# A change to a kernel

A Trainium2 kernel in raw Bass. Each change is traced through the code before it is run; then its result is given, and at the end why.

## The inputs

From the reference program:

~~~python
kernel_name = 'mk_dlrm_tower_d1_rec_r8_8b0d45'
~~~

The reference program's inputs, by name, type and shape:

~~~text
dense_ctx: float32 [2048, 16]
ids: int32 [2048, 39]
tbl_0: float32 [12500, 64]
tbl_1: float32 [125000, 64]
tbl_2: float32 [1000, 64]
tbl_3: float32 [1250, 64]
tbl_4: float32 [125000, 64]
tbl_5: float32 [1000, 64]
tbl_6: float32 [125000, 64]
tbl_7: float32 [1000, 64]
tbl_8: float32 [1000, 64]
tbl_9: float32 [1250, 64]
tbl_10: float32 [1250, 64]
tbl_11: float32 [12500, 64]
tbl_12: float32 [1000, 64]
tbl_13: float32 [12500, 64]
tbl_14: float32 [1000, 64]
tbl_15: float32 [1250, 64]
tbl_16: float32 [1250, 64]
tbl_17: float32 [1250, 64]
tbl_18: float32 [1250, 64]
tbl_19: float32 [1000, 64]
tbl_20: float32 [1000, 64]
tbl_21: float32 [12500, 64]
tbl_22: float32 [1000, 64]
tbl_23: float32 [1000, 64]
tbl_24: float32 [1250, 64]
tbl_25: float32 [12500, 64]
tbl_26: float32 [12500, 64]
tbl_27: float32 [1250, 64]
tbl_28: float32 [1000, 64]
tbl_29: float32 [1000, 64]
tbl_30: float32 [1000, 64]
tbl_31: float32 [12500, 64]
tbl_32: float32 [1000, 64]
tbl_33: float32 [1250, 64]
tbl_34: float32 [1250, 64]
tbl_35: float32 [1000, 64]
tbl_36: float32 [1250, 64]
tbl_37: float32 [1000, 64]
tbl_38: float32 [1000, 64]
W_top1: float32 [272, 512]
b_top1: float32 [512]
W_top2: float32 [512, 256]
b_top2: float32 [256]
W_top3: float32 [256, 1]
L0_rec_p_weight: float32 [4096, 256]
~~~

## The kernel

This version passes the check below.

~~~python
import concourse.bass as bass
from concourse import mybir
from contextlib import ExitStack
BATCH = 2048
EMB = 64
OUTER = 256
HID1 = 512
HID2 = 256
DENSE = 16
P = 128
TILES = BATCH // P
CHUNK_TILES = 4
CHUNKS = TILES // CHUNK_TILES
CB = CHUNK_TILES * P
GATHER_SLOTS = 8
ROWS_P = 125
SMALL_J, MID_J = 8, 10
N_SMALL, N_MID = 16, 4
N_HOT = N_SMALL + N_MID
N_FIRST = 12
SEGMENTS = [(0, N_FIRST, SMALL_J), (N_FIRST, N_SMALL - N_FIRST, SMALL_J), (N_SMALL, N_MID, MID_J)]
BUILT = [0, N_FIRST * SMALL_J, N_SMALL * SMALL_J]
J = [SMALL_J] * N_SMALL + [MID_J] * N_MID
START = [sum(J[:n]) for n in range(N_HOT)]
KT = sum(J)
SLOTS = 4
NARROW = 2
ROTS = EMB // 2
TURN = ROTS // 2
PAIR_TILES = ROTS // 2
PRODS = 3
SPAN = TURN + PAIR_TILES + P
def split_tables(rows):
    small = [f for f, r in enumerate(rows) if r == SMALL_J * ROWS_P][:N_SMALL]
    mid = [f for f, r in enumerate(rows) if r == MID_J * ROWS_P][:N_MID]
    hot = small + mid
    return hot, [f for f in range(len(rows)) if f not in hot]
def tower(nc, dense_t, ids, ids_hot, tables, w1, b1, w2, b2, w3, pair_a, pair_b, eye, turns, row_of, out):
    fp32, bf16, fp16, i32 = mybir.dt.float32, mybir.dt.bfloat16, mybir.dt.float16, mybir.dt.int32
    fp32r = mybir.dt.float32r
    ALU = mybir.AluOpType
    ACT = mybir.ActivationFunctionType
    AX = mybir.AxisListType
    FIELDS = len(tables)
    hot, cold = split_tables([t.shape[0] for t in tables])
    COLD = len(cold)
    FLAT = N_HOT * BATCH // P
    ids_rows = nc.dram_tensor("ids_rows", (N_HOT, BATCH), fp16)
    with ExitStack() as ctx:
        def sb(name, shape, dt):
            return ctx.enter_context(nc.sbuf_tensor(name, shape, dt))
        def ps(name, shape):
            return ctx.enter_context(nc.psum_tensor(name, shape, fp32))
        def sem(name):
            return ctx.enter_context(nc.semaphore(name))
        index = sb("index", [P, GATHER_SLOTS, FIELDS], i32)
        gathered = sb("gathered", [P, GATHER_SLOTS, COLD, EMB], fp32)
        cold_sum = sb("cold_sum", [P, TILES, EMB], fp32)
        ids_raw = sb("ids_raw", [P, FLAT], i32)
        ids_h = sb("ids_h", [P, FLAT], fp16)
        ids_bc = sb("ids_bc", [P, 2, BATCH], fp16)
        eye_sb = sb("eye_sb", [P, P], fp32)
        turn_sb = sb("turn_sb", [P, SPAN + 2 * P], fp32)
        turn_r = sb("turn_r", [P, SPAN + 2 * P], fp32r)
        row_sb = sb("row_sb", [P, SMALL_J + MID_J], fp32)
        stage = sb("stage", [P, 2, MID_J * EMB], fp32)
        halves = sb("halves", [P, 2, MID_J, 2 * EMB], fp32r)
        onehot = sb("onehot", [P, SLOTS, BATCH], fp32r)
        narrow = sb("narrow", [P, NARROW, BATCH], bf16)
        wa = sb("wa", [P, PAIR_TILES + 1, OUTER], fp32)
        late = sb("late", [P, (PAIR_TILES + 1) * OUTER], fp32)
        wb = late[:, :].rearrange("p (k o) -> p k o", k=PAIR_TILES + 1)
        z_sb = late[:, 0:2 * CB].rearrange("p (m b) -> p m b", m=2)
        h1_sb = late[:, 2 * CB:6 * CB].rearrange("p (m b) -> p m b", m=4)
        h2_sb = late[:, 6 * CB:8 * CB].rearrange("p (m b) -> p m b", m=2)
        w_last = sb("w_last", [P, OUTER], fp32r)
        w1_sb = sb("w1_sb", [P, OUTER // P, HID1], fp32)
        w1d_raw = sb("w1d_raw", [DENSE, HID1], fp32)
        w1d_parts = sb("w1d_parts", [DENSE, 2, HID1], fp32r)
        w1d_four = sb("w1d_four", [4 * DENSE, HID1], fp32)
        w1d_sb = sb("w1d_sb", [4 * DENSE, HID1], fp32r)
        w2_sb = sb("w2_sb", [P, HID1 // P, HID2], fp32)
        w3_sb = sb("w3_sb", [P, HID2 // P], fp32)
        b1_sb = sb("b1_sb", [P, HID1 // P], fp32)
        b2_sb = sb("b2_sb", [P, HID2 // P], fp32)
        dense_raw = sb("dense_raw", [4 * DENSE, BATCH], fp32)
        dense_sb = sb("dense_sb", [4 * DENSE, BATCH], fp32r)
        acc_sb = sb("acc_sb", [P, CB], fp32)
        s_rep = sb("s_rep", [P, CB], fp32)
        s_parts = sb("s_parts", [P, CB], fp32r)
        prod = sb("prod", [P, PRODS, CB], fp32)
        prod_last = sb("prod_last", [P, CB], fp32r)
        y_sb = sb("y_sb", [1, BATCH], fp32)
        acc_ps = ps("acc_ps", [P, CHUNKS, CB])
        rot_ps = ps("rot_ps", [P, 2, CB])
        z_ps = ps("z_ps", [P, 2, CB])
        index_landed = [sem(f"index_landed{i}") for i in range(GATHER_SLOTS)]
        ids_landed = sem("ids_landed")
        ids_cast = sem("ids_cast")
        ids_stored = sem("ids_stored")
        ids_bc_landed = [sem(f"ids_bc_landed{i}") for i in range(2)]
        row_landed = sem("row_landed")
        const_landed = sem("const_landed")
        table_landed = [sem(f"table_landed{i}") for i in range(2)]
        pair_w_landed = sem("pair_w_landed")
        dense_landed = sem("dense_landed")
        weight_landed = sem("weight_landed")
        tile_landed = [sem(f"tile_landed{i}") for i in range(GATHER_SLOTS)]
        tiles_begun = sem("tiles_begun")
        slot_free = sem("slot_free")
        high_ready = sem("high_ready")
        low_ready = sem("low_ready")
        direct_ready = sem("direct_ready")
        narrow_ready = sem("narrow_ready")
        wide_ready = sem("wide_ready")
        hot_free = sem("hot_free")
        cold_added = sem("cold_added")
        acc_copied = sem("acc_copied")
        fold_done = sem("fold_done")
        rep_copied = sem("rep_copied")
        s_high_ready = sem("s_high_ready")
        s_parts_ready = sem("s_parts_ready")
        pair_w_ready = sem("pair_w_ready")
        w_last_high = sem("w_last_high")
        dense_high = sem("dense_high")
        w1d_ready = sem("w1d_ready")
        dense_ready = sem("dense_ready")
        w1d_placed = sem("w1d_placed")
        w1d_copied = sem("w1d_copied")
        turns_ready = sem("turns_ready")
        rot_done = sem("rot_done")
        prod_ready = sem("prod_ready")
        last_high = sem("last_high")
        prod_used = sem("prod_used")
        z_copied = sem("z_copied")
        h1_done = sem("h1_done")
        h1_ready = sem("h1_ready")
        h2_done = sem("h2_done")
        h2_ready = sem("h2_ready")
        y_done = sem("y_done")
        y_copied = sem("y_copied")
        out_landed = sem("out_landed")
        STEPS = PAIR_TILES + 1
        block = ctx.enter_context(nc.Block())
        def next_rows(g):
            return SEGMENTS[g + 1][2] if g + 1 < len(SEGMENTS) else None
        @block.sync
        def _(sp):
            ids_tiles = ids.rearrange("(t p) f -> p t f", p=P)
            def load_table(n):
                sp.dma_start(stage[0:ROWS_P, n % 2, 0:J[n] * EMB],
                             tables[hot[n]].rearrange("(p j) e -> p (j e)", j=J[n])).then_inc(table_landed[n % 2], 16)
            def load_ids(n):
                sp.dma_start(ids_bc[:, n % 2, :], bass.AP(ids_rows, n * BATCH, [[0, P], [1, BATCH]]))\
                    .then_inc(ids_bc_landed[n % 2], 16)
            def next_indices(begin, end):
                for t in range(begin, end):
                    sp.wait_ge(tile_landed[t % GATHER_SLOTS], t // GATHER_SLOTS * 16 * COLD)
                    sp.dma_start(index[:, t % GATHER_SLOTS, :], ids_tiles[:, t, :])\
                        .then_inc(index_landed[t % GATHER_SLOTS], 16)
            sp.dma_start(ids_raw[:, :], bass.AP(ids_hot.tensor, 0, [[FLAT, P], [1, FLAT]])).then_inc(ids_landed, 16)
            sp.dma_start(index[:, 0, :], ids_tiles[:, 0, :]).then_inc(index_landed[0], 16)
            load_table(0)
            sp.dma_start(row_sb[:, :], row_of).then_inc(row_landed, 16)
            load_table(1)
            sp.wait_ge(ids_cast, 1)
            sp.dma_start(bass.AP(ids_rows, 0, [[FLAT, P], [1, FLAT]]), ids_h[:, :]).then_inc(ids_stored, 16)
            sp.wait_ge(ids_stored, 16)
            load_ids(0)
            load_ids(1)
            for u in range(1, GATHER_SLOTS):
                sp.dma_start(index[:, u, :], ids_tiles[:, u, :]).then_inc(index_landed[u], 16)
            for n in range(2, N_HOT):
                sp.wait_ge(low_ready, n - 1)
                load_table(n)
                sp.wait_ge(narrow_ready, START[n - 1] // 2)
                load_ids(n)
                if n == 4:
                    sp.dma_start(eye_sb[:, :], eye).then_inc(const_landed, 16)
                    sp.dma_start(turn_sb[:, :], turns).then_inc(const_landed, 16)
                    sp.dma_start(wa[:, :, :], pair_a).then_inc(pair_w_landed, 16)
                if n == 6:
                    sp.dma_start(wb[0:EMB, 0, :], pair_b[0:EMB, 0, :]).then_inc(pair_w_landed, 16)
                    sp.dma_start(wb[:, 1:, :], pair_b[:, 1:, :]).then_inc(pair_w_landed, 16)
                if n == 8:
                    for i in range(4):
                        sp.dma_start(dense_raw[i * DENSE:(i + 1) * DENSE, :], dense_t).then_inc(dense_landed, 16)
                    sp.dma_start(w1d_raw[:, :], w1[OUTER:OUTER + DENSE, :]).then_inc(dense_landed, 16)
                    sp.dma_start(w1_sb[:, :, :], w1[0:OUTER, :].rearrange("(k p) m -> p k m", p=P))\
                        .then_inc(weight_landed, 16)
                    sp.dma_start(w2_sb[:, :, :], w2.rearrange("(k p) m -> p k m", p=P)).then_inc(weight_landed, 16)
                    with nc.allow_non_contiguous_dma(reason="a few hundred single elements"):
                        sp.dma_start(w3_sb[:, :], w3.rearrange("(k p) o -> p (k o)", p=P)).then_inc(weight_landed, 16)
                        sp.dma_start(b1_sb[:, :], b1.rearrange("(k p) -> p k", p=P)).then_inc(weight_landed, 16)
                        sp.dma_start(b2_sb[:, :], b2.rearrange("(k p) -> p k", p=P)).then_inc(weight_landed, 16)
                if n == N_SMALL - 1:
                    next_indices(GATHER_SLOTS, GATHER_SLOTS + CHUNK_TILES)
            sp.wait_ge(w1d_ready, 2)
            for i in range(4):
                sp.dma_start(w1d_four[i * DENSE:(i + 1) * DENSE, :], w1d_parts[:, i % 2, :].bitcast(fp32))\
                    .then_inc(w1d_placed, 16)
            next_indices(GATHER_SLOTS + CHUNK_TILES, TILES)
            sp.wait_ge(y_copied, CHUNKS)
            sp.dma_start(out.rearrange("b o -> o b"), y_sb[:, :]).then_inc(out_landed, 16)
            sp.wait_ge(out_landed, 16)
        @block.gpsimd
        def _(pool):
            with pool.Fori(0, TILES // GATHER_SLOTS) as turn:
                for u in range(GATHER_SLOTS):
                    pool.wait_ge(index_landed[u], (turn + 1) * 16)
                    pool.wait_ge(slot_free, turn * GATHER_SLOTS + u + 1)
                    pool.sem_inc(tiles_begun, 1)
                    for g, f in enumerate(cold):
                        nc.gpsimd.indirect_dma_start(
                            out=gathered[:, u, g, :], out_offset=None, in_=tables[f],
                            in_offset=bass.IndirectOffsetOnAxis(ap=index[:, u, f:f + 1], axis=0),
                        ).then_inc(tile_landed[u], 16)
        def rows_of(h, j):
            return (stage[0:ROWS_P, h, 0:j * EMB].rearrange("p (j e) -> p j e", e=EMB),
                    halves[0:ROWS_P, h, 0:j, 0:EMB], halves[0:ROWS_P, h, 0:j, EMB:2 * EMB])
        @block.scalar
        def _(act):
            act.sem_inc(wide_ready, NARROW)
            def high(h, j):
                rows, hi, _ = rows_of(h, j)
                nc.scalar.activation(hi, rows, ACT.Copy).then_inc(high_ready, 1)
            def pair(g, m, behind):
                first, _, j_count = SEGMENTS[g]
                for h in range(2):
                    for j in range(j_count):
                        q = h * j_count + j
                        if j == j_count // 2 and (h == 0 or behind):
                            act.wait_ge(table_landed[1 - h], m * 16 + (first // 2 + 1 + h) * 16)
                            act.wait_ge(hot_free, m * (2 * j_count) + (BUILT[g] + h * j_count + SLOTS))
                            high(1 - h, behind if h else j_count)
                        if j % 2:
                            act.wait_ge(narrow_ready, m * j_count + (BUILT[g] // 2 + q // 2 + 1))
                            act.wait_ge(hot_free, m * (2 * j_count) + (BUILT[g] + q + 1))
                            nc.scalar.activation(onehot[0:ROWS_P, q % SLOTS, :], narrow[0:ROWS_P, q // 2 % NARROW, :],
                                                 ACT.Copy).then_inc(wide_ready, 1)
            act.wait_ge(table_landed[0], 16)
            high(0, J[0])
            for g, (_, n, j) in enumerate(SEGMENTS):
                with act.Fori(0, n // 2 - 1) as m:
                    pair(g, m, j)
                pair(g, n // 2 - 1, next_rows(g))
            act.wait_ge(weight_landed, 16 * 5)
            def relu(layer, sb_out, bank, bias, done, ready, count):
                act.wait_ge(done, count)
                nc.scalar.activation(sb_out, bank, ACT.Relu, bias=bias).then_inc(ready, 1)
            def hidden2(c, m):
                relu(2, h2_sb[:, m, :], z_ps[:, m, :], b2_sb[:, m:m + 1], h2_done, h2_ready, 2 * c + m + 1)
            def output(c):
                act.wait_ge(y_done, c + 1)
                nc.scalar.activation(y_sb[:, c * CB:(c + 1) * CB], acc_ps[0:1, c, :], ACT.Copy).then_inc(y_copied, 1)
            for c in range(CHUNKS):
                act.wait_ge(cold_added, c + 1)
                nc.scalar.activation(acc_sb[:, :], acc_ps[:, c, :], ACT.Copy).then_inc(acc_copied, 1)
                if c:
                    hidden2(c - 1, 0)
                act.wait_ge(fold_done, 2 * c + 1)
                nc.scalar.activation(s_rep[:, :], rot_ps[:, 0, :], ACT.Copy).then_inc(rep_copied, 1)
                if c:
                    hidden2(c - 1, 1)
                    output(c - 1)
                act.wait_ge(prod_used, (c + 1) * STEPS)
                for m in range(2):
                    nc.scalar.activation(z_sb[:, m, :], z_ps[:, m, :], ACT.Copy).then_inc(z_copied, 1)
                for m in range(4):
                    relu(1, h1_sb[:, m, :], (rot_ps, z_ps)[m // 2][:, m % 2, :], b1_sb[:, m:m + 1],
                         h1_done, h1_ready, 4 * c + m + 1)
            hidden2(CHUNKS - 1, 0)
            hidden2(CHUNKS - 1, 1)
            output(CHUNKS - 1)
        @block.vector
        def _(dve):
            dve.sem_inc(slot_free, GATHER_SLOTS)
            dve.wait_ge(ids_landed, 16)
            nc.vector.tensor_copy(ids_h[:, :], ids_raw[:, :]).then_inc(ids_cast, 1)
            dve.wait_ge(row_landed, 16)
            def low(h, j):
                rows, hi, lo = rows_of(h, j)
                nc.vector.tensor_tensor(lo, rows, hi.bitcast(fp32), ALU.subtract).then_inc(low_ready, 1)
            def pair(g, m, behind):
                first, _, j_count = SEGMENTS[g]
                for h in range(2):
                    dve.wait_ge(ids_bc_landed[h], m * 16 + (first // 2 + 1) * 16)
                    for j in range(j_count):
                        q = h * j_count + j
                        column = (j_count - SMALL_J) * SMALL_J // 2 + j
                        if j % 2:
                            dve.wait_ge(wide_ready, m * j_count + (BUILT[g] // 2 + q // 2 + 1))
                            target, ready = narrow[0:ROWS_P, q // 2 % NARROW, :], narrow_ready
                        else:
                            dve.wait_ge(hot_free, m * (2 * j_count) + (BUILT[g] + q + 1))
                            target, ready = onehot[0:ROWS_P, q % SLOTS, :], direct_ready
                        nc.vector.tensor_scalar(target, ids_bc[0:ROWS_P, h, :], row_sb[0:ROWS_P, column:column + 1],
                                                None, ALU.is_equal).then_inc(ready, 1)
                        if j == j_count - 1 and (h == 0 or behind):
                            dve.wait_ge(high_ready, m * 2 + (first + h + 2))
                            low(1 - h, behind if h else j_count)
            def sum_tile(t):
                slot = t % GATHER_SLOTS
                dve.wait_ge(tile_landed[slot], (t // GATHER_SLOTS + 1) * 16 * COLD)
                nc.vector.tensor_reduce(cold_sum[:, t, :], gathered[:, slot, :, :].rearrange("p g e -> p e g"),
                                        AX.X, ALU.add).then_inc(slot_free, 1)
            dve.wait_ge(high_ready, 1)
            low(0, J[0])
            for g, (_, n, j) in enumerate(SEGMENTS):
                with dve.Fori(0, n // 2 - 1) as m:
                    pair(g, m, j)
                pair(g, n // 2 - 1, next_rows(g))
                if g == 0:
                    for t in range(CHUNK_TILES):
                        sum_tile(t)
                if g == 1:
                    dve.wait_ge(dense_landed, 16 * 5)
                    nc.vector.tensor_copy(w1d_parts[:, 0, :], w1d_raw[:, :]).then_inc(w1d_ready, 1)
                    dve.wait_ge(w1d_ready, 1)
                    nc.vector.tensor_tensor(w1d_parts[:, 1, :], w1d_raw[:, :], w1d_parts[:, 0, :].bitcast(fp32),
                                            ALU.subtract).then_inc(w1d_ready, 1)
            def pair_weights(k):
                rows = P if k else EMB
                nc.vector.tensor_tensor(wa[0:rows, k, :], wa[0:rows, k, :], wb[0:rows, k, :], ALU.add)\
                    .then_inc(pair_w_ready, 1)
            BETWEEN = [PAIR_TILES // 4 + 3 * u for u in range(CHUNK_TILES)]
            def products(c):
                dve.wait_ge(fold_done, 2 * c + 2)
                nc.vector.tensor_copy(s_parts[:, :], rot_ps[:, 1, :]).then_inc(s_high_ready, 1)
                dve.wait_ge(s_high_ready, c + 1)
                nc.vector.tensor_tensor(s_parts[EMB:P, :], rot_ps[EMB:P, 1, :], s_parts[EMB:P, :].bitcast(fp32),
                                        ALU.subtract).then_inc(s_parts_ready, 1)
                dve.wait_ge(rep_copied, c + 1)
                for k in range(STEPS):
                    n = c * STEPS + k
                    if c == 0:
                        pair_weights(k)
                    dve.wait_ge(rot_done, n + 1)
                    if n >= PRODS:
                        dve.wait_ge(prod_used, n + 1 - PRODS)
                    nc.vector.tensor_tensor(prod[:, n % PRODS, :], rot_ps[:, k % 2, :], s_rep[:, :], ALU.mult)\
                        .then_inc(prod_ready, 1)
                    if c == 0 and k in BETWEEN:
                        sum_tile(CHUNK_TILES + BETWEEN.index(k))
                last = prod[:, (c * STEPS + PAIR_TILES) % PRODS, :]
                dve.wait_ge(prod_ready, (c + 1) * STEPS)
                nc.vector.tensor_copy(prod_last[:, :], last).then_inc(last_high, 1)
                dve.wait_ge(last_high, 2 * c + 1)
                nc.vector.tensor_tensor(prod_last[EMB:P, :], last[EMB:P, :], prod_last[EMB:P, :].bitcast(fp32),
                                        ALU.subtract).then_inc(last_high, 1)
                if c == 0:
                    dve.wait_ge(pair_w_ready, STEPS)
                    nc.vector.tensor_copy(w_last[:, :], wa[:, PAIR_TILES, :]).then_inc(w_last_high, 1)
                    dve.wait_ge(w_last_high, 1)
                    for at in (ROTS, 3 * ROTS):
                        part = w_last[at:at + ROTS, :]
                        nc.vector.tensor_tensor(part, wa[at:at + ROTS, PAIR_TILES, :], part.bitcast(fp32),
                                                ALU.subtract).then_inc(w_last_high, 1)
            dve.wait_ge(const_landed, 16 * 2)
            nc.vector.tensor_copy(turn_r[:, :], turn_sb[:, :]).then_inc(turns_ready, 1)
            dve.wait_ge(pair_w_landed, 16 * 3)
            for c in range(CHUNKS):
                products(c)
                if c == 0:
                    nc.vector.tensor_copy(dense_sb[:, :], dense_raw[:, :]).then_inc(dense_high, 1)
                    dve.wait_ge(dense_high, 1)
                    nc.vector.tensor_tensor(dense_sb[2 * DENSE:4 * DENSE, :], dense_raw[2 * DENSE:4 * DENSE, :],
                                            dense_sb[2 * DENSE:4 * DENSE, :].bitcast(fp32), ALU.subtract)\
                        .then_inc(dense_ready, 1)
                    dve.wait_ge(w1d_placed, 16 * 4)
                    nc.vector.tensor_copy(w1d_sb[:, :], w1d_four[:, :]).then_inc(w1d_copied, 1)
                elif c + 1 < CHUNKS:
                    for u in range(CHUNK_TILES):
                        sum_tile((c + 1) * CHUNK_TILES + u)
        @block.tensor
        def _(pe):
            pe.sem_inc(hot_free, SLOTS)
            def pair(g, m):
                first, _, j_count = SEGMENTS[g]
                for h in range(2):
                    pe.wait_ge(low_ready, m * 2 + (first + h + 1))
                    for j in range(j_count):
                        q = h * j_count + j
                        if j % 2:
                            pe.wait_ge(wide_ready, m * j_count + (BUILT[g] // 2 + q // 2 + 1 + NARROW))
                        else:
                            pe.wait_ge(direct_ready, m * j_count + (BUILT[g] // 2 + q // 2 + 1))
                        for c in range(CHUNKS):
                            last = nc.tensor.matmul(acc_ps[:, c, :], halves[0:ROWS_P, h, j, :],
                                                    onehot[0:ROWS_P, q % SLOTS, c * CB:(c + 1) * CB],
                                                    start=isinstance(m, int) and g == 0 and q == 0, stop=False,
                                                    skip_group_check=True)
                        last.then_inc(hot_free, 1)
            for g, (_, n, _) in enumerate(SEGMENTS):
                if g == 0:
                    pair(0, 0)
                with pe.Fori(1 if g == 0 else 0, n // 2) as m:
                    pair(g, m)
            def add_cold(c):
                pe.wait_ge(slot_free, GATHER_SLOTS + (c + 1) * CHUNK_TILES)
                for u in range(CHUNK_TILES):
                    last = nc.tensor.matmul(acc_ps[0:EMB, c, u * P:(u + 1) * P], cold_sum[:, c * CHUNK_TILES + u, :],
                                            eye_sb[:, :], start=False, stop=u == CHUNK_TILES - 1, skip_group_check=True)
                last.then_inc(cold_added, 1)
            def fold(c):
                pe.wait_ge(acc_copied, c + 1)
                for bank, at in ((0, SPAN), (1, 0)):
                    nc.tensor.matmul(rot_ps[:, bank, :], turn_sb[:, at:at + P], acc_sb[:, :], start=True, stop=True)\
                        .then_inc(fold_done, 1)
            def rotate(k):
                at = TURN + k if k < PAIR_TILES else SPAN + P
                nc.tensor.matmul(rot_ps[:, k % 2, :], turn_r[:, at:at + P], s_parts[:, :],
                                 start=True, stop=True).then_inc(rot_done, 1)
            def hidden1(c):
                for m in range(4):
                    bank = (rot_ps, z_ps)[m // 2][:, m % 2, :]
                    if m == 2:
                        pe.wait_ge(z_copied, 2 * c + 2)
                    nc.tensor.matmul(bank, w1d_sb[:, m * P:(m + 1) * P], dense_sb[:, c * CB:(c + 1) * CB],
                                     start=True, stop=False)
                    for k in range(2):
                        pe.wait_ge(z_copied, 2 * c + k + 1)
                        last = nc.tensor.matmul(bank, w1_sb[:, k, m * P:(m + 1) * P], z_sb[:, k, :],
                                                start=False, stop=k == 1)
                    last.then_inc(h1_done, 1)
            def hidden2(c, m):
                for k in range(4):
                    pe.wait_ge(h1_ready, 4 * c + max(k + 1, 3 + m))
                    last = nc.tensor.matmul(z_ps[:, m, :], w2_sb[:, k, m * P:(m + 1) * P], h1_sb[:, k, :],
                                            start=k == 0, stop=k == 3)
                last.then_inc(h2_done, 1)
            def output(c):
                for k in range(2):
                    pe.wait_ge(h2_ready, 2 * c + k + 1)
                    last = nc.tensor.matmul(acc_ps[0:1, c, :], w3_sb[:, k:k + 1], h2_sb[:, k, :],
                                            start=k == 0, stop=k == 1)
                last.then_inc(y_done, 1)
            pe.wait_ge(const_landed, 16 * 2)
            for c in range(CHUNKS):
                add_cold(c)
                if c:
                    hidden2(c - 1, 0)
                fold(c)
                if c:
                    hidden2(c - 1, 1)
                pe.wait_ge(s_parts_ready, c + 1)
                pe.wait_ge(rep_copied, c + 1)
                if c == 0:
                    pe.wait_ge(turns_ready, 1)
                rotate(0)
                rotate(1)
                if c:
                    output(c - 1)
                for k in range(STEPS):
                    n = c * STEPS + k
                    if c == 0:
                        pe.wait_ge(pair_w_ready, k + 1)
                    pe.wait_ge(prod_ready, n + 1)
                    if k == PAIR_TILES:
                        pe.wait_ge(last_high, 2 * c + 2)
                        if c == 0:
                            pe.wait_ge(w_last_high, 3)
                    for m in range(2):
                        columns = slice(m * P, (m + 1) * P)
                        if k < PAIR_TILES:
                            last = nc.tensor.matmul(z_ps[:, m, :], wa[:, k, columns], prod[:, n % PRODS, :],
                                                    start=k == 0, stop=False)
                        else:
                            last = nc.tensor.matmul(z_ps[:, m, :], w_last[:, columns], prod_last[:, :],
                                                    start=False, stop=True)
                    last.then_inc(prod_used, 1)
                    if k + 2 < STEPS:
                        rotate(k + 2)
                if c == 0:
                    pe.wait_ge(weight_landed, 16 * 5)
                    pe.wait_ge(w1d_copied, 1)
                    pe.wait_ge(dense_ready, 1)
                hidden1(c)
            hidden2(CHUNKS - 1, 0)
            hidden2(CHUNKS - 1, 1)
            output(CHUNKS - 1)
_FIELDS = 39
_TABLES = [f"tbl_{f}" for f in range(_FIELDS)]
_PLAIN = ["ids"] + _TABLES + ["W_top1", "b_top1", "W_top2", "b_top2", "W_top3"]
def pair_order():
    import numpy as np
    lane = np.arange(EMB)[:, None]
    k = np.arange(PAIR_TILES)[None, :]
    first_i, second_i = lane + 0 * k, (lane + TURN) % EMB + 0 * k
    i = np.concatenate([first_i, second_i])
    j = np.concatenate([first_i + TURN + k, second_i + k]) % EMB
    last = np.arange(ROTS)
    last_i = np.concatenate([last, last, (last + TURN) % ROTS, (last + TURN) % ROTS])[:, None]
    return np.concatenate([i, last_i], axis=1), np.concatenate([j, last_i + ROTS], axis=1)
def kernel(**inputs):
    import numpy as np
    import concourse.bacc as bacc
    from concourse.bass_utils import run_bass_kernel_spmd
    arrays = {f"in_{name}": np.ascontiguousarray(inputs[name]) for name in _PLAIN}
    hot, _ = split_tables([inputs[t].shape[0] for t in _TABLES])
    arrays["in_dense_t"] = np.ascontiguousarray(np.asarray(inputs["dense_ctx"]).T)
    arrays["in_ids_hot"] = np.ascontiguousarray(np.asarray(inputs["ids"]).T[hot])
    i, j = pair_order()
    pair_w = np.asarray(inputs["L0_rec_p_weight"])
    arrays["in_pair_a"] = np.ascontiguousarray(pair_w[i * EMB + j])
    arrays["in_pair_b"] = np.ascontiguousarray(pair_w[j * EMB + i])
    arrays["in_eye"] = np.eye(P, dtype=np.float32)
    half = np.arange(EMB)
    takes = np.concatenate([np.arange(SPAN), half, half + TURN, half + ROTS, half + TURN + ROTS])
    arrays["in_turns"] = (np.arange(P)[:, None] % EMB == takes[None, :] % EMB).astype(np.float32)
    lane = np.arange(P)[:, None]
    arrays["in_row_of"] = np.concatenate(
        [lane * rows + np.arange(rows)[None, :] for rows in (SMALL_J, MID_J)], axis=1).astype(np.float32)
    nc = bacc.Bacc("TRN2", target_bir_lowering=False, num_devices=1)
    ap = {name: nc.dram_tensor(name, a.shape, mybir.dt.from_np(a.dtype), kind="ExternalInput").ap()
          for name, a in arrays.items()}
    y = nc.dram_tensor("y", (BATCH, 1), mybir.dt.float32, kind="ExternalOutput").ap()
    tower(nc, ap["in_dense_t"], ap["in_ids"], ap["in_ids_hot"], [ap[f"in_{t}"] for t in _TABLES], ap["in_W_top1"],
          ap["in_b_top1"], ap["in_W_top2"], ap["in_b_top2"], ap["in_W_top3"], ap["in_pair_a"], ap["in_pair_b"],
          ap["in_eye"], ap["in_turns"], ap["in_row_of"], y)
    return run_bass_kernel_spmd(nc, [arrays], core_ids=[0]).results[0]["y"]
~~~

## The check

Each version is built for the chip and then run in the instruction-level simulator with its race detector on. The run must end, and the outputs must be finite and agree with the reference within bounds. A version can fail by a data race, a semaphore race, a deadlock, NaN or inf, wrong values, a read of memory that it has not written, or a refusal by the build. The simulator fills memory that was never written with NaN and refuses most reads of bytes that still belong to an earlier tile. The race detector takes semaphore waits and drains, with what follows from them, as order. Queue order serves between TensorE's matmuls and transposes, except in the row-tile case below; on another engine it does not order a compute instruction's write after an earlier compute instruction's read, whatever the distance. It also counts as data races, when nothing orders them, two engines on one PSUM bank and 32-partition quadrant, reads included; two matmuls from different row tiles of one tiling mode into one bank and quadrant; and two Pool instructions in which different Q7 cores both read or both write the same 16 partitions, the cores being counted from each operand's start partition. A wait on an engine's compute instruction covers its earlier compute instructions. Most reads of SBUF or PSUM bytes last written under another tensor's name are refused, padding included.

## Change 1, to the kernel above

~~~diff
--- before.py
+++ after.py
@@ -29,13 +29,13 @@
 TURN = ROTS // 2
 PAIR_TILES = ROTS // 2
 PRODS = 3
-SPAN = TURN + PAIR_TILES + P
+SPAN = PAIR_TILES + P
 def split_tables(rows):
     small = [f for f, r in enumerate(rows) if r == SMALL_J * ROWS_P][:N_SMALL]
     mid = [f for f, r in enumerate(rows) if r == MID_J * ROWS_P][:N_MID]
     hot = small + mid
     return hot, [f for f in range(len(rows)) if f not in hot]
-def tower(nc, dense_t, ids, ids_hot, tables, w1, b1, w2, b2, w3, pair_a, pair_b, eye, turns, row_of, out):
+def tower(nc, dense_t, ids, ids_hot, tables, w1, b1, w2, b2, w3, pair_a, pair_b, eye, fold_of, turns, row_of, out):
     fp32, bf16, fp16, i32 = mybir.dt.float32, mybir.dt.bfloat16, mybir.dt.float16, mybir.dt.int32
     fp32r = mybir.dt.float32r
     ALU = mybir.AluOpType
@@ -60,8 +60,9 @@
         ids_h = sb("ids_h", [P, FLAT], fp16)
         ids_bc = sb("ids_bc", [P, 2, BATCH], fp16)
         eye_sb = sb("eye_sb", [P, P], fp32)
-        turn_sb = sb("turn_sb", [P, SPAN + 2 * P], fp32)
-        turn_r = sb("turn_r", [P, SPAN + 2 * P], fp32r)
+        fold_sb = sb("fold_sb", [P, P], fp32)
+        turn_sb = sb("turn_sb", [P, SPAN + P], fp32)
+        turn_r = sb("turn_r", [P, SPAN + P], fp32r)
         row_sb = sb("row_sb", [P, SMALL_J + MID_J], fp32)
         stage = sb("stage", [P, 2, MID_J * EMB], fp32)
         halves = sb("halves", [P, 2, MID_J, 2 * EMB], fp32r)
@@ -73,6 +74,7 @@
         z_sb = late[:, 0:2 * CB].rearrange("p (m b) -> p m b", m=2)
         h1_sb = late[:, 2 * CB:6 * CB].rearrange("p (m b) -> p m b", m=4)
         h2_sb = late[:, 6 * CB:8 * CB].rearrange("p (m b) -> p m b", m=2)
+        w_sum = sb("w_sum", [P, OUTER], fp32)
         w_last = sb("w_last", [P, OUTER], fp32r)
         w1_sb = sb("w1_sb", [P, OUTER // P, HID1], fp32)
         w1d_raw = sb("w1d_raw", [DENSE, HID1], fp32)
@@ -121,7 +123,7 @@
         s_high_ready = sem("s_high_ready")
         s_parts_ready = sem("s_parts_ready")
         pair_w_ready = sem("pair_w_ready")
-        w_last_high = sem("w_last_high")
+        w_last_ready = sem("w_last_ready")
         dense_high = sem("dense_high")
         w1d_ready = sem("w1d_ready")
         dense_ready = sem("dense_ready")
@@ -177,6 +179,7 @@
                 load_ids(n)
                 if n == 4:
                     sp.dma_start(eye_sb[:, :], eye).then_inc(const_landed, 16)
+                    sp.dma_start(fold_sb[:, :], fold_of).then_inc(const_landed, 16)
                     sp.dma_start(turn_sb[:, :], turns).then_inc(const_landed, 16)
                     sp.dma_start(wa[:, :, :], pair_a).then_inc(pair_w_landed, 16)
                 if n == 6:
@@ -258,8 +261,8 @@
                 nc.scalar.activation(acc_sb[:, :], acc_ps[:, c, :], ACT.Copy).then_inc(acc_copied, 1)
                 if c:
                     hidden2(c - 1, 0)
-                act.wait_ge(fold_done, 2 * c + 1)
-                nc.scalar.activation(s_rep[:, :], rot_ps[:, 0, :], ACT.Copy).then_inc(rep_copied, 1)
+                act.wait_ge(fold_done, c + 1)
+                nc.scalar.activation(s_rep[:, :], rot_ps[:, 1, :], ACT.Copy).then_inc(rep_copied, 1)
                 if c:
                     hidden2(c - 1, 1)
                     output(c - 1)
@@ -287,6 +290,9 @@
                     dve.wait_ge(ids_bc_landed[h], m * 16 + (first // 2 + 1) * 16)
                     for j in range(j_count):
                         q = h * j_count + j
+                        if j == j_count - 1 and (h == 0 or behind):
+                            dve.wait_ge(high_ready, m * 2 + (first + h + 2))
+                            low(1 - h, behind if h else j_count)
                         column = (j_count - SMALL_J) * SMALL_J // 2 + j
                         if j % 2:
                             dve.wait_ge(wide_ready, m * j_count + (BUILT[g] // 2 + q // 2 + 1))
@@ -296,9 +302,6 @@
                             target, ready = onehot[0:ROWS_P, q % SLOTS, :], direct_ready
                         nc.vector.tensor_scalar(target, ids_bc[0:ROWS_P, h, :], row_sb[0:ROWS_P, column:column + 1],
                                                 None, ALU.is_equal).then_inc(ready, 1)
-                        if j == j_count - 1 and (h == 0 or behind):
-                            dve.wait_ge(high_ready, m * 2 + (first + h + 2))
-                            low(1 - h, behind if h else j_count)
             def sum_tile(t):
                 slot = t % GATHER_SLOTS
                 dve.wait_ge(tile_landed[slot], (t // GATHER_SLOTS + 1) * 16 * COLD)
@@ -323,9 +326,19 @@
                 rows = P if k else EMB
                 nc.vector.tensor_tensor(wa[0:rows, k, :], wa[0:rows, k, :], wb[0:rows, k, :], ALU.add)\
                     .then_inc(pair_w_ready, 1)
+            def last_weights():
+                nc.vector.tensor_tensor(w_sum[:, :], wa[:, PAIR_TILES, :], wb[:, PAIR_TILES, :], ALU.add)\
+                    .then_inc(w_last_ready, 1)
+                dve.wait_ge(w_last_ready, 1)
+                nc.vector.tensor_copy(w_last[:, :], w_sum[:, :]).then_inc(w_last_ready, 1)
+                dve.wait_ge(w_last_ready, 2)
+                for at in (ROTS, 3 * ROTS):
+                    part = w_last[at:at + ROTS, :]
+                    nc.vector.tensor_tensor(part, w_sum[at:at + ROTS, :], part.bitcast(fp32), ALU.subtract)\
+                        .then_inc(w_last_ready, 1)
             BETWEEN = [PAIR_TILES // 4 + 3 * u for u in range(CHUNK_TILES)]
             def products(c):
-                dve.wait_ge(fold_done, 2 * c + 2)
+                dve.wait_ge(fold_done, c + 1)
                 nc.vector.tensor_copy(s_parts[:, :], rot_ps[:, 1, :]).then_inc(s_high_ready, 1)
                 dve.wait_ge(s_high_ready, c + 1)
                 nc.vector.tensor_tensor(s_parts[EMB:P, :], rot_ps[EMB:P, 1, :], s_parts[EMB:P, :].bitcast(fp32),
@@ -333,13 +346,15 @@
                 dve.wait_ge(rep_copied, c + 1)
                 for k in range(STEPS):
                     n = c * STEPS + k
-                    if c == 0:
+                    if c == 0 and k < PAIR_TILES:
                         pair_weights(k)
                     dve.wait_ge(rot_done, n + 1)
                     if n >= PRODS:
                         dve.wait_ge(prod_used, n + 1 - PRODS)
                     nc.vector.tensor_tensor(prod[:, n % PRODS, :], rot_ps[:, k % 2, :], s_rep[:, :], ALU.mult)\
                         .then_inc(prod_ready, 1)
+                    if c == 0 and k == 2:
+                        last_weights()
                     if c == 0 and k in BETWEEN:
                         sum_tile(CHUNK_TILES + BETWEEN.index(k))
                 last = prod[:, (c * STEPS + PAIR_TILES) % PRODS, :]
@@ -348,15 +363,7 @@
                 dve.wait_ge(last_high, 2 * c + 1)
                 nc.vector.tensor_tensor(prod_last[EMB:P, :], last[EMB:P, :], prod_last[EMB:P, :].bitcast(fp32),
                                         ALU.subtract).then_inc(last_high, 1)
-                if c == 0:
-                    dve.wait_ge(pair_w_ready, STEPS)
-                    nc.vector.tensor_copy(w_last[:, :], wa[:, PAIR_TILES, :]).then_inc(w_last_high, 1)
-                    dve.wait_ge(w_last_high, 1)
-                    for at in (ROTS, 3 * ROTS):
-                        part = w_last[at:at + ROTS, :]
-                        nc.vector.tensor_tensor(part, wa[at:at + ROTS, PAIR_TILES, :], part.bitcast(fp32),
-                                                ALU.subtract).then_inc(w_last_high, 1)
-            dve.wait_ge(const_landed, 16 * 2)
+            dve.wait_ge(const_landed, 16 * 3)
             nc.vector.tensor_copy(turn_r[:, :], turn_sb[:, :]).then_inc(turns_ready, 1)
             dve.wait_ge(pair_w_landed, 16 * 3)
             for c in range(CHUNKS):
@@ -404,11 +411,10 @@
                 last.then_inc(cold_added, 1)
             def fold(c):
                 pe.wait_ge(acc_copied, c + 1)
-                for bank, at in ((0, SPAN), (1, 0)):
-                    nc.tensor.matmul(rot_ps[:, bank, :], turn_sb[:, at:at + P], acc_sb[:, :], start=True, stop=True)\
-                        .then_inc(fold_done, 1)
+                nc.tensor.matmul(rot_ps[:, 1, :], fold_sb[:, :], acc_sb[:, :], start=True, stop=True)\
+                    .then_inc(fold_done, 1)
             def rotate(k):
-                at = TURN + k if k < PAIR_TILES else SPAN + P
+                at = k if k < PAIR_TILES else SPAN
                 nc.tensor.matmul(rot_ps[:, k % 2, :], turn_r[:, at:at + P], s_parts[:, :],
                                  start=True, stop=True).then_inc(rot_done, 1)
             def hidden1(c):
@@ -435,7 +441,7 @@
                     last = nc.tensor.matmul(acc_ps[0:1, c, :], w3_sb[:, k:k + 1], h2_sb[:, k, :],
                                             start=k == 0, stop=k == 1)
                 last.then_inc(y_done, 1)
-            pe.wait_ge(const_landed, 16 * 2)
+            pe.wait_ge(const_landed, 16 * 3)
             for c in range(CHUNKS):
                 add_cold(c)
                 if c:
@@ -444,22 +450,22 @@
                 if c:
                     hidden2(c - 1, 1)
                 pe.wait_ge(s_parts_ready, c + 1)
-                pe.wait_ge(rep_copied, c + 1)
                 if c == 0:
                     pe.wait_ge(turns_ready, 1)
                 rotate(0)
+                pe.wait_ge(rep_copied, c + 1)
                 rotate(1)
                 if c:
                     output(c - 1)
                 for k in range(STEPS):
                     n = c * STEPS + k
-                    if c == 0:
+                    if c == 0 and k < PAIR_TILES:
                         pe.wait_ge(pair_w_ready, k + 1)
                     pe.wait_ge(prod_ready, n + 1)
                     if k == PAIR_TILES:
                         pe.wait_ge(last_high, 2 * c + 2)
                         if c == 0:
-                            pe.wait_ge(w_last_high, 3)
+                            pe.wait_ge(w_last_ready, 4)
                     for m in range(2):
                         columns = slice(m * P, (m + 1) * P)
                         if k < PAIR_TILES:
@@ -506,8 +512,10 @@
     arrays["in_pair_b"] = np.ascontiguousarray(pair_w[j * EMB + i])
     arrays["in_eye"] = np.eye(P, dtype=np.float32)
     half = np.arange(EMB)
-    takes = np.concatenate([np.arange(SPAN), half, half + TURN, half + ROTS, half + TURN + ROTS])
-    arrays["in_turns"] = (np.arange(P)[:, None] % EMB == takes[None, :] % EMB).astype(np.float32)
+    rep = np.concatenate([half, half + TURN])
+    arrays["in_fold"] = (np.arange(P)[:, None] % EMB == rep[None, :] % EMB).astype(np.float32)
+    takes = np.concatenate([np.arange(SPAN) + TURN, rep + ROTS])
+    arrays["in_turns"] = (rep[:, None] % EMB == takes[None, :] % EMB).astype(np.float32)
     lane = np.arange(P)[:, None]
     arrays["in_row_of"] = np.concatenate(
         [lane * rows + np.arange(rows)[None, :] for rows in (SMALL_J, MID_J)], axis=1).astype(np.float32)
@@ -517,5 +525,5 @@
     y = nc.dram_tensor("y", (BATCH, 1), mybir.dt.float32, kind="ExternalOutput").ap()
     tower(nc, ap["in_dense_t"], ap["in_ids"], ap["in_ids_hot"], [ap[f"in_{t}"] for t in _TABLES], ap["in_W_top1"],
           ap["in_b_top1"], ap["in_W_top2"], ap["in_b_top2"], ap["in_W_top3"], ap["in_pair_a"], ap["in_pair_b"],
-          ap["in_eye"], ap["in_turns"], ap["in_row_of"], y)
+          ap["in_eye"], ap["in_fold"], ap["in_turns"], ap["in_row_of"], y)
     return run_bass_kernel_spmd(nc, [arrays], core_ids=[0]).results[0]["y"]
~~~

### Trace

1. The hunks in order.
- `SPAN` goes from 160 to 144; `tower` gains `fold_of`.
- New `fold_sb` [128,128] fp32; `turn_sb` and `turn_r` shrink from 416 to 272 columns.
- New `w_sum` [128,256] fp32; `w_last_high` becomes `w_last_ready`.
- SP: a third DMA on `const_landed` loads `fold_sb`.
- ScalarE: waits `fold_done >= c + 1` and copies `s_rep` from `rot_ps[:, 1, :]` instead of bank 0.
- VectorE `pair`: `low` moves ahead of the last `is_equal` of each half.
- VectorE: new `last_weights()` at c=0, k=2; `products` waits `fold_done >= c + 1`; `pair_weights` only for k<16; old `w_last` block removed; `const_landed` waited to 48.
- TensorE: `fold` is one matmul into `rot_ps[:, 1, :]`; `rotate` offsets change; `const_landed` to 48; the `rep_copied` wait moves between `rotate(0)` and `rotate(1)`; `w_last_ready >= 4`.
- Host: `in_fold`, a new `in_turns`, the call.

2. Constants. `const_landed` now gets three DMAs, 48 in all, and both VectorE and TensorE wait for `16 * 3`. `fold_sb` is written by its DMA under its own name before `fold(0)` reads it. `in_turns` has 144 + 128 = 272 columns, matching `SPAN + P`. `rotate(15)` reads columns 15..142 and `rotate(16)` reads 144..271, both in range. Space per partition: +512 for `fold_sb`, +1024 for `w_sum`, −576 twice for the turn tensors, net +384 bytes. The growth is small and no sum is taken.

3. The moved `low`, first half of the first pair: g=0, m=0, h=0, j=7. VectorE waits `high_ready >= 2`. ScalarE issues that `high(1, 8)` at j=4 after `table_landed[1] >= 16` and `hot_free >= 4`, which the initial `pe.sem_inc(hot_free, SLOTS)` meets. Before it, ScalarE needs from VectorE only `narrow_ready` for j=1 and j=3, which VectorE raised earlier. No cycle forms here.

4. h=1, j=7 (q=15). VectorE waits `high_ready >= 3`. ScalarE's `high(0, 8)` at j=4 needs `table_landed[0] >= 32` and `hot_free >= 12`, meaning q=0..7 are consumed. SP's `load_table(2)` needs only `low_ready >= 1`. `load_table(3)` sits behind `load_ids(2)`, which needs `narrow_ready >= START[1] // 2` = 4, met in h=0. Nothing waits on the q=15 compare. For the middle-size segment with j_count=10, `high` comes at j=5 and `low` at j=9, the same shape. The move creates no deadlock.

5. Does the earlier `low` overwrite `halves[:, 1-h]` while TensorE still reads it? `low` follows `high_ready`, and `high` followed `act.wait_ge(hot_free, ... BUILT[g] + h * j_count + SLOTS)`, which covers every matmul of the previous half. That chain closes the overwrite. Did anything rely on `low_ready` implying the last compare? SP guards `ids_bc` with its own `sp.wait_ge(narrow_ready, START[n - 1] // 2)`: for n=2 the value is 4, the compare at q=7. TensorE waits `wide_ready` or `direct_ready` for each q. Both guards stand independently of `low_ready`.

6. The fold, c=0. TensorE waits `acc_copied >= 1`, writes `rot_ps[:, 1, :]`, and raises `fold_done` to 1. `rot_ps` is [128, 2, 512] fp32, so index 1 is 2 KiB per partition, one whole bank over all four quadrants. In the old code there were two increments per chunk: ScalarE waited `2 * c + 1` and read bank 0, VectorE waited `2 * c + 2` and read bank 1. Each engine had its own bank.

7. The readers after the change.
- ScalarE: `act.wait_ge(fold_done, c + 1)`, then `nc.scalar.activation(s_rep[:, :], rot_ps[:, 1, :], ACT.Copy)`.
- VectorE: `dve.wait_ge(fold_done, c + 1)`, then `nc.vector.tensor_copy(s_parts[:, :], rot_ps[:, 1, :])`, then the subtract that reads `rot_ps[EMB:P, 1, :]`.

Both are released by the same increment, value 1 at c=0. The question is whether any line orders the ScalarE read against the two VectorE reads.

8. VectorE side. Ahead of its copy at c=0 stand `const_landed`, `pair_w_landed` and `fold_done`. From ScalarE these carry only `acc_copied >= 1` through TensorE, and that is the copy of `acc_ps` issued before the `s_rep` copy. `dve.wait_ge(rep_copied, c + 1)` comes after both VectorE reads, so it orders only the later products.

9. ScalarE side. Ahead of the `s_rep` copy at c=0 stand `weight_landed`, `cold_added >= 1` and `fold_done >= 1`. ScalarE never waits on `s_high_ready` or `s_parts_ready`. `cold_added` follows `slot_free >= 12`, raised by `sum_tile(0..3)` long before `products(0)`. So neither read is ordered before the other. The Trainium skill, in "PSUM — Partial Sum Buffer", states that two different engines on one bank and quadrant collide, a ScalarE read against a VectorE read included, and that colliding readers mostly get wrong data. The check counts two engines on one PSUM bank and quadrant as a data race, reads included. Both reads span all 128 partitions of the same bank, so this is a data race at c=0, repeated at c=1, 2 and 3 with `fold_done` values 2, 3 and 4.

10. The moved `rep_copied` wait on TensorE. `rotate(0)` writes bank 0, which ScalarE no longer reads for `s_rep`. For c=1 its previous reader is the relu with m=0 (`h1_ready` = 1), covered by `hidden2(0, 0)` waiting `h1_ready >= 3`. `rotate(1)` writes bank 1 after `s_parts_ready >= c + 1` and `rep_copied >= c + 1`, covering both readers. `fold(1)` writes bank 1 after `acc_copied >= 2`, which covers ScalarE's earlier relu on that bank. TensorE's writes are ordered.

11. `last_weights()`. It reads `wa[:, 16, :]` and `wb[:, 16, :]` after `pair_w_landed >= 48`, and writes `w_sum` in full before reading it under `w_last_ready >= 1`. The increments are 1 + 1 + 2 = 4, matching `pe.wait_ge(w_last_ready, 4)`. Both inputs of each subtract start on the same partition, 32 or 96. `wb` aliases `late`. ScalarE writes `z_sb` after `prod_used >= 17`, which follows `prod_ready >= 17` on VectorE and so covers the earlier `wb` reads. `pair_w_ready` reaches 16 and TensorE asks at most 16.

12. Values. `in_fold` equals the old columns from `SPAN` (`half`, `half + TURN`), so `s_rep` is unchanged. `s_parts` row p now holds element `rep[p] % 64`: rows 0..63 the high parts, rows 64..127 the low parts shifted by 16. `in_turns` matches on `rep[:, None] % EMB`, so each column picks one high row and one low row of the same element. Column k + p takes element k + p + 16, as the old `TURN + k` did. The last block is `rep + ROTS`, as before. The arithmetic agrees.

13. Weighing. The semaphore counts, shapes, values and the moved `low` all close on printed lines. One fault remains: the unordered ScalarE and VectorE reads of `rot_ps[:, 1, :]` after `fold_done`. The missing order is structural and holds on every schedule. It is met at chunk 0, before any output is written. The forecast is a data race, a PSUM bank conflict on `rot_ps` bank 1.

Verdict before the run: it fails with a data race (chance of passing: 3 in 100).

### Result

The version failed with a data race.

~~~text
PsumBankConflict: PSUM bank conflict (core 0): Activation READ(rot_ps) and the earlier DVE READ(rot_ps) both use PSUM bank 5, partitions 0-31, and nothing orders them: the earlier instruction is DVE instruction #197 and engine Activation is only synchronized with DVE instructions through #195.
Prior Instruction I-1361 : DVE TensorCopy wait:S[fold_done]>=1 out=[dt.float32r@s_parts_set:[[512, 128], [1, 512]]] in=[dt.float32@rot_ps_set+512:[[1024, 128], [1, 512]]]  update:S[s_high_ready]++1
Current Instruction I-949 : ACT Activation wait:S[fold_done]>=1 out=[dt.float32@s_rep_set:[[512, 128], [1, 512]]] in=[dt.float32@rot_ps_set+512:[[1024, 128], [1, 512]], 0, 1, 0] func=ActivationFunctionType.Copy  update:S[rep_copied]++1
~~~

## Trying a fix

Step 9 found this fault: ScalarE's `s_rep` copy, Activation I-949, and VectorE's `s_parts` copy, I-1361, both read bank 5 after `fold_done` 1. ScalarE must wait for VectorE's subtract as well; waiting on `s_parts_ready` there keeps `rotate(0)` free of the `s_rep` copy.

~~~diff
--- before.py
+++ after.py
@@ -262,5 +262,5 @@
                 if c:
                     hidden2(c - 1, 0)
-                act.wait_ge(fold_done, c + 1)
+                act.wait_ge(s_parts_ready, c + 1)
                 nc.scalar.activation(s_rep[:, :], rot_ps[:, 1, :], ACT.Copy).then_inc(rep_copied, 1)
                 if c:
~~~

`s_parts_ready` comes from the subtract, which follows VectorE's copy and its `fold_done` wait, so ScalarE's read comes after both VectorE reads and the matmul. VectorE needs only `acc_copied` and the earlier chunk's ScalarE work before that point, and its `rep_copied` wait comes later, so no cycle forms. TensorE still waits for `rep_copied` before `rotate(1)`. Counts stay at one per chunk and no space is added. A second hidden fault is the remaining risk. Chance of passing: 92 in 100.

The patched version passed the check.

The run confirms that the patched version passes the simulator check; it was not run on a chip. The patch cures the fault and gives up the overlap of the `s_rep` copy with VectorE's two reads. "ScalarE must wait" is too strong: VectorE waiting for `rep_copied` before its reads would also order them. "VectorE needs only `acc_copied` and the earlier chunk's ScalarE work" omits, at chunk 0, the one-hot loop's `high_ready` and `wide_ready`.

## Why change 1 failed

The rule comes from the check: two engines on one PSUM bank and quadrant need an order, reads included. In the earlier kernel VectorE's read was safe because ScalarE copied from `rot_ps[:, 0, :]`, another bank.

A chip could go wrong too (not run): the Trainium skill, "PSUM — Partial Sum Buffer", reports that overlapping ScalarE and VectorE reads of one bank and quadrant raise `PSUM_COLLISION` and mostly return wrong data.

The trace in hindsight. Steps 7 to 9 decided it. One sentence of step 4 is false as written, "Nothing waits on the q=15 compare": `load_ids(3)` waits for `narrow_ready >= START[2] // 2` = 8, and ScalarE's conversion for q=15 waits for `narrow_ready` at 8, and the q=15 compare raises it to 8. The step's conclusion stands, because `high(0, 8)` and `load_table(2)`, on which the moved `low` depends, are issued before either of these waits. The patched version keeps the moved `low`, `last_weights()`, the new `in_fold` and `in_turns`, and the `rep_copied` wait between `rotate(0)` and `rotate(1)`, which agrees with steps 3 to 5 and 10 to 12 in the simulator.

To carry over. When a change merges two matmul outputs into one PSUM bank, list every engine that reads or writes that bank and, where two of them touch the same 32-partition quadrant, check that a semaphore wait or what follows from one orders them against each other, since reads by two engines released by the same increment can collide. Let one engine read only after the other's last read of the shared quadrants, or let one engine evacuate the bank and the other read the SBUF copy after waiting on it.
